# A change to a kernel

A Trainium2 kernel in raw Bass. Each change is traced through the code before it is run; then its result is given, and at the end why.

## The inputs

From the reference program:

~~~python
kernel_name = 'mk_sandwich_d1_jaxref_r4_a9d572'
~~~

The reference program's inputs, by name, type and shape:

~~~text
L0_attn_x: float32 [4, 512, 512]
L0_attn_W_xproj: float32 [96, 512]
L0_attn_W_dt: float32 [512, 64]
L0_attn_b_dt: float32 [512]
L0_attn_A_log: float32 [512, 16]
L0_attn_D_param: float32 [512]
L0_ffn_router_w: float32 [32, 512]
L0_ffn_e_bias: float32 [32]
L0_ffn_W_gate: float32 [32, 512, 256]
L0_ffn_W_up: float32 [32, 512, 256]
L0_ffn_W_down: float32 [32, 256, 512]
L0_ffn_shared_gate: float32 [512, 512]
L0_ffn_shared_up: float32 [512, 512]
L0_ffn_shared_down: float32 [512, 512]
~~~

## The kernel

This version passes the check below. Parts that the changes do not touch are left out, as marked.

~~~python
from contextlib import ExitStack
import concourse.bass as bass
from concourse import mybir
F32 = mybir.dt.float32
I32 = mybir.dt.int32
U32 = mybir.dt.uint32
ACT = mybir.ActivationFunctionType
ALU = mybir.AluOpType
AX_X = mybir.AxisListType.X
P = 128
B, L, D = 4, 512, 512
T = B * L
TT = L // P
DT = D // P
N = 16
R = 64
XE = R + 2 * N
E, K = 32, 4
NG, TKG = 8, 3
EG = E // NG
I = 256
IT = I // P
IS = 512
ST = IS // P
CAP = -(-T * 5 // (4 * E))
CAPW = 96
SLOTS = E * CAP
SCALE = 2.5
EPS = 1e-5
WE = DT * I * 2 + IT * D
WBUF = 4
DA_RING = 3
BC_RING = 4
POST_END = 20
BIG = 1.0e6
POST_WIDE = {6: ("lg", 0), **{8 + 2 * i: ("g", i) for i in range(ST)}, **{9 + 2 * i: ("u", i) for i in range(ST)},
             **{16 + i: ("dn", i) for i in range(TT)}}
FRONT_WIDE = {3: ("xdbl", 0)}
FRONT_DRAW = 5
POST_LIGHT = {**{(5, j): ("x2T", j) for j in range(4)}, (7, 0): ("sc", 0), (9, 1): ("mT", 0), (10, 0): ("pos", 0)}
FRONT_LIGHT = {**{(2, j): ("xnT", j) for j in range(4)}, **{(4, j): ("yi", j) for j in range(4)}, (6, 0): ("bc", 0)}
def beside(n, b):
    return ([("post", n + N, b - 2)] if b >= 2 and n + N < POST_END else []) + \
           ([("post", n, b - 1)] if b >= 1 else []) + ([("front", n, b + 1)] if b + 1 < B else [])
def slots_of_all():
    for n in range(N):
        for j in range(4):
            yield -1, n, j, [("front", n, 0)]
    for b in range(B):
        for n in range(N):
            for j in range(4):
                yield b, n, j, beside(n, b)
    for n in range(POST_END):
        for j in range(4):
            yield B, n, j, ([("post", n + N, B - 2)] if n + N < POST_END else []) + [("post", n, B - 1)]
def bank_turns():
    wide, light = [], []
    for _, _, j, pieces in slots_of_all():
        for piece, n, b in pieces:
# ... lines 60 to 68 left out
MISC = bank_turns()
def norm_order():
    return [("x", b) for b in range(B)] + [(what, b) for b in range(B) for what in ("y", "x1")] + \
        [("sum", b) for b in range(B)]
NORM = {u: i for i, u in enumerate(norm_order())}
def norm_place(what, b):
    return {"x": b, "sum": b, "y": B, "x1": B + 1}[what]
def sandwich(nc, x, wxT, wdT, b_dt, A_log, Dp, rwT, e_bias, wexp, sgT, suT, sdT, out):
    with ExitStack() as ctx:
        def sb(name, shape, dt=F32):
            return ctx.enter_context(nc.sbuf_tensor(name, shape, dt))
        def sem(name):
            return ctx.enter_context(nc.semaphore(name))
        x2_rows = nc.dram_tensor("x2_rows", [T + CAP, D], F32).ap()
        ffn_rows = nc.dram_tensor("ffn_rows", [T + CAP, D], F32).ap()
        slot_table = nc.dram_tensor("slot_table", [SLOTS, 2], I32).ap()
        b_rows = nc.dram_tensor("b_rows", [B, N, L], F32).ap()
        arena = sb("arena", [P, WBUF * WE + 4 * D + 2 * (DT + 2 * IT) * CAPW + 2 * D])
        used = [0]
        def cut(n):
            used[0] += n
            assert used[0] <= arena.shape[1]
            return arena[:, used[0] - n:used[0]]
# ... lines 92 to 96 left out
        wring = [arena[:, k * WE:(k + 1) * WE] for k in range(WBUF)]
# ... lines 98 to 104 left out
        xall = sb("xall", [P, B, TT, D])
        y = sb("y", [P, 2, TT, D])
        nrm = sb("nrm", [P, TT, D])
        onep = nrm
        xnT = [sb("xnT0", [P, DT, L]), xnT1]
        dxd = xnT
        tr = sb("tr", [P, DT, L])
# ... lines 112 to 119 left out
        ebias, dcol = sb("ebias", [P, E]), sb("dcol", [P, DT])
        bdt, nA = sb("bdt", [P, DT]), sb("nA", [P, DT, N])
        ident, mhalf = sb("ident", [P, P]), sb("mhalf", [P, TT])
        iota_e, tok, ones = sb("iota_e", [P, E]), sb("tok", [P, B * TT], I32), sb("ones", [E, L])
        stat, mv = sb("stat", [P, B + 2, TT, 6]), sb("mv", [P, B + 2, TT, 2])
        vpe, rstd = sb("vpe", [P, B + 2, TT]), sb("rstd", [P, B + 2, TT])
        shift = sb("shift", [P, B + 2, TT])
        lgT, score, scb = sb("lgT", [E, L]), sb("score", [P, TT, E]), sb("scb", [P, TT, E])
        pair, gs = sb("pair", [P, 5, TT * NG]), sb("gs", [P, TT * NG])
        top8, top8i, topf = sb("top8", [P, TT, 8]), sb("top8i", [P, TT, 8], U32), sb("topf", [P, TT, 8])
        geq, gmask = sb("geq", [P, TT, TKG, NG]), sb("gmask", [P, TT, NG])
        onehot, picked = sb("onehot", [P, TT, K, E]), sb("picked", [P, TT, K, E])
        mask, count, carry = sb("mask", [P, TT, E]), sb("count", [E, L]), sb("carry", [E, 1])
        wsel, wsum = sb("wsel", [P, TT, K]), sb("wsum", [P, TT])
        possel, over, dest = sb("possel", [P, TT, K]), sb("over", [P, TT, K]), sb("dest", [P, TT, K])
        desti = sb("desti", [P, 2, TT * K], I32)
        entry = sb("entry", [P, 2, TT, K, 2], I32)
        slots = sb("slots", [CAP, E, 2], I32)
        def bank(name):
            return ctx.enter_context(nc.psum_tensor(name, [P, 512], F32))[:, :]
# ... lines 140 to 152 left out
        dve_seq, pool_seq = sem("dve_seq"), sem("pool_seq")
# ... lines 154 to 157 left out
        log1p_ready, delta_ready, dxd_ready = sem("log1p_ready"), sem("delta_ready"), sem("dxd_ready")
        yn_ready, x1_ready, x2_ready = sem("yn_ready"), sem("x1_ready"), sem("x2_ready")
        x2_stored = sem("x2_stored")
        mask_ready, dest_ready = sem("mask_ready"), sem("dest_ready")
# ... lines 162 to 166 left out
        w_loaded = [sem(f"w_loaded{k}") for k in range(WBUF)]
# ... lines 168 to 174 left out
        def wait_full(eng, *u):
            k, turn = MISC[u]
            eng.wait_ge(misc_full[k], turn + 1)
            return ps_misc[k]
        def wait_taken(eng, *u):
            k, turn = MISC[u]
            eng.wait_ge(misc_taken[k], turn + 1)
        def taken(*u):
            return misc_taken[MISC[u][0]]
        def unit(b, n, j):
            return (b * N + n) * 4 + j
        block = ctx.enter_context(nc.Block())
        @block.sync
        def _(sp):
# ... lines 189 to 214 left out
            def front(n, b):
                if n == 4:
                    wait_taken(sp, "xdbl", b, 0)
                    sp.dma_start(b_rows[b], xdbl[R:R + N, :]).then_inc(b_stored, 16)
            def post(n, b):
                if n == 5:
                    sp.wait_ge(x2_ready, 4 * (b + 1))
                    sp.dma_start(x2_rows[b * L:(b + 1) * L, :].rearrange("(t p) d -> p t d", p=P), nrm[:]).then_inc(x2_stored, 16)
                if n >= 16:
                    k = b * TT + n - 16
                    wait_taken(sp, "dn", b, n - 16)
                    sp.dma_start(ffn_rows[k * P:(k + 1) * P, :], shout[:, k % 2]).then_inc(shared_stored[k % 2], 16)
            for b, n, j, pieces in slots_of_all():
                if j != 3:
                    continue
                if b == B and 4 <= n < 4 + WBUF:
                    sp.wait_ge(y_added, 4 * N * B)
                    sp.dma_start(wring[n - 4], wexp[n - 4]).then_inc(w_loaded[n - 4], 16)
                if b == B and n == 16:
                    for k in range(2):
                        sp.wait_ge(slots_written[k], 16 * TT * K * B // 2)
                    sp.dma_start(slots[:], slot_table.rearrange("(e c) k -> c e k", c=CAP)).then_inc(slots_loaded, 16)
# ... lines 237 to 255 left out
        def _(pe):
            def turn4(dst, full, src, width=P):
                for j in range(4):
                    k = src(j).shape[0]
                    last = nc.tensor.transpose(dst[0:src(j).shape[1], j * width:j * width + k], src(j), ident[0:k, 0:k])
                last.then_inc(full, 1)
            def open_bank(u):
                k, turn = MISC[u]
                if turn > 0:
                    pe.wait_ge(misc_taken[k], turn)
                return ps_misc[k], misc_full[k]
# ... lines 267 to 318 left out
            def turn_h(u):
                s, tt = divmod(u, 4)
                pe.wait_ge(h_ready, 4 * (s + 1))
                if u >= 2:
                    pe.wait_ge(y_added, u - 1)
                turn4(ps_ht[u % 2], ht_ready, lambda dt: h[:, s % 2, dt, tt * P:(tt + 1) * P])
            pe.wait_ge(pool_const, 2)
            pe.wait_ge(small_loaded, 16 * 7)
            for b, n, j, pieces in slots_of_all():
                u = unit(b, n, j) - 4
                if 0 <= u < 4 * N * B:
                    turn_h(u)
                for piece, m, c in pieces:
                    if m == 8 and piece == "post" and j == 0:
                        pe.wait_ge(shared_loaded, 16 * 3)
                    li = (POST_LIGHT if piece == "post" else FRONT_LIGHT).get((m, j))
                    if li:
# ... lines 336 to 386 left out
        def _(act):
            def take(u, dst, src, func=ACT.Copy, **kw):
                wait_full(act, *u)
                nc.scalar.activation(dst, src, func, **kw).then_inc(taken(*u), 1)
            def ps(*u):
                return ps_misc[MISC[u][0]]
            def exp_dA(u):
                (b, n), dt = divmod(u // 4, N), u % 4
                if n == 0 and dt == 0:
                    act.wait_ge(delta_ready, 4 * (b + 1))
                if u >= DA_RING:
                    act.wait_ge(h_ready, u - DA_RING + 1)
                nc.scalar.activation(ps_dA[u % DA_RING], delta[b % 2][:, dt, :], ACT.Exp, scale=nA[:, dt, n:n + 1]).then_inc(dA_ready, 1)
            def normalise(what, b, tt, rows, dst, done):
                place = norm_place(what, b)
                if tt == 0:
                    act.wait_ge(rstd_ready, NORM[what, b] + 1)
                nc.scalar.activation(dst, rows, ACT.Identity, bias=shift[:, place, tt:tt + 1], scale=rstd[:, place, tt:tt + 1]).then_inc(done, 1)
            def front(n, j, b):
                if n == 1:
                    if b >= 1 and j == 0:
                        act.wait_ge(log1p_ready, 4 * b)
                    normalise("x", b, j, xall[:, b, j], nrm[:, j, :], xn_ready)
                if n == 2:
                    if b >= 2 and j == 0:
                        act.wait_ge(dbx_ready, 4 * N * (b - 1))
                    take(("xnT", b, j), xnT[b % 2][:, j, :], ps("xnT", b, j))
                if n == 3:
                    wait_taken(act, "xnT", b, j)
                    nc.scalar.activation(tr[:, j, :], xnT[b % 2][:, j, :], ACT.Copy, scale=dcol[:, j:j + 1]).then_inc(xD_ready, 1)
                    if j == 3:
                        take(("xdbl", b, 0), xdbl[:, :], ps("xdbl", b, 0)[0:XE, :])
                if n == 4:
                    if b >= 2 and j == 0:
                        act.wait_ge(x1_ready, 4 * (b - 1))
                    if b == 1 and j == 0:
                        act.wait_ge(filled, 48)
                    take(("yi", b, j), y[:, b % 2, j], ps("yi", b, j))
                if n == 5:
                    wait_full(act, "draw", b, j)
                    nc.scalar.activation(soft[:, j], ps("draw", b, j), ACT.Abs, bias=bdt[:, j:j + 1]).then_inc(abs_ready, 1)
                    nc.scalar.activation(delta[b % 2][:, j, :], ps("draw", b, j), ACT.Relu, bias=bdt[:, j:j + 1]).then_inc(taken("draw", b, j), 1)
                if n == 6:
                    act.wait_ge(abs_ready, 4 * b + j + 1)
                    nc.scalar.activation(soft[:, j], soft[:, j], ACT.Exp, scale=-1.0).then_inc(exp_ready, 1)
                if n == 7:
                    act.wait_ge(exp_ready, 4 * b + j + 1)
                    if b >= 2 and j == 0:
                        act.wait_ge(x2_stored, 16 * (b - 1))
                        wait_full(act, "x2T", b - 2, 3)
                    nc.scalar.activation(onep[:, j, :], soft[:, j], ACT.Identity, bias=1.0).then_inc(onep_ready, 1)
                if n == 8 and j == 0:
                    for i in range(DT):
                        act.wait_ge(corr_ready, 4 * b + i + 1)
                        nc.scalar.activation(soft[:, i], soft[:, i], ACT.Ln, bias=1.0).then_inc(ln_ready, 1)
            def post(n, j, b):
                if n == 2:
                    normalise("y", b, j, y[:, b % 2, j], y[:, b % 2, j], yn_ready)
                if n == 4:
                    normalise("x1", b, j, xall[:, b, j], nrm[:, j, :], x2_ready)
                if n == 5:
                    take(("x2T", b, j), tr[:, j, :], ps("x2T", b, j))
                if (n, j) == (6, 3):
                    take(("lg", b, 0), lgT[:, :], ps("lg", b, 0)[0:E, :])
                if (n, j) == (7, 0):
                    take(("sc", b, 0), score[:, :, :].rearrange("p a e -> p (a e)"), ps("sc", b, 0)[:, 0:TT * E],
                         ACT.Exp, scale=-1.0)
                if n in (9, 11, 13, 15) and j == 0:
                    i = (n - 9) // 2
                    wait_full(act, "g", b, i)
                    if 4 * b + i >= 2:
                        wait_taken(act, "g", *divmod(4 * b + i - 2, 4))
                    nc.scalar.activation(th[:, i % 2], ps("g", b, i), ACT.Tanh, scale=0.5).then_inc(tanh_ready, 1)
                if n >= 16 and j == 3:
                    i = n - 16
                    k = b * TT + i
                    if k >= 2:
                        act.wait_ge(shared_stored[k % 2], 16 * (k // 2))
                    take(("dn", b, i), shout[:, k % 2], ps("dn", b, i))
# ... lines 466 to 480 left out
            def silu(q, r):
                act.wait_ge(gu_ready, q * 4 + (r + 3))
                act.wait_ge(hid_ready, q * 4 + (r + 1))
                nc.scalar.activation(sg[r % 2][:, :, :].rearrange("p a c -> p (a c)"), ps_gu[r % 2][:, 0:IT * CAPW], ACT.Silu).then_inc(silu_ready, 1)
# ... lines 485 to 516 left out
        @block.vector
        def _(dve):
            steps = [0]
            def then(ins):
                steps[0] += 1
                ins.then_inc(dve_seq, 1)
                dve.wait_ge(dve_seq, steps[0])
            def variance(what, b, tt, rows):
                place = norm_place(what, b)
                last = nc.vector.bn_stats(stat[:, place, tt, :], rows)
                if tt == TT - 1:
                    then(last)
                    for t in range(TT):
                        last = nc.vector.bn_aggr(mv[:, place, t, :], stat[:, place, t, :])
                    last.then_inc(var_ready, 1)
            def scan(u):
                s, dt = divmod(u, 4)
                dve.wait_ge(dA_ready, u + 1)
                dve.wait_ge(dbx_ready, u + 1)
                if s >= 2:
                    dve.wait_ge(ht_ready, 4 * (s - 1))
                nc.vector.tensor_tensor_scan(h[:, s % 2, dt], ps_dA[u % DA_RING], dbx[:, s % 2, dt, :], 0.0,
                                             ALU.mult, ALU.add).then_inc(h_ready, 1)
            def add_y(u):
                (b, n), tt = divmod(u // 4, N), u % 4
                dve.wait_ge(ht_ready, u + 1)
                if n == 0:
                    wait_taken(dve, "yi", b, tt)
                else:
                    dve.wait_ge(y_added, u - 3)
                nc.vector.scalar_tensor_tensor(out=y[:, b % 2, tt], in0=ps_ht[u % 2][:, :],
                                               scalar=bct[:, b % 2, tt, R + N + n:R + N + n + 1], in1=y[:, b % 2, tt],
                                               op0=ALU.mult, op1=ALU.add).then_inc(y_added, 1)
            def add_delta(b, i):
                dve.wait_ge(log1p_ready, 4 * b + i + 1)
                nc.vector.tensor_tensor(delta[b % 2][:, i, :], delta[b % 2][:, i, :], soft[:, i], ALU.add).then_inc(delta_ready, 1)
            def front(n, j, b):
                if b == 0 and n < B:
                    if j == 0:
                        dve.wait_ge(x_loaded[n], 16)
                    variance("x", n, j, xall[:, n, j, :])
                if (n, j) == (6, 1):
                    ps = wait_full(dve, "bc", b, 0)
                    nc.vector.tensor_copy(bct[:, b % 2].rearrange("p a e -> p (a e)"), ps[:, 0:TT * XE]).then_inc(taken("bc", b, 0), 1)
                if n == 7:
                    dve.wait_ge(onep_ready, 4 * b + j + 1)
                    nc.vector.scalar_tensor_tensor(out=onep[:, j], in0=onep[:, j], scalar=1.0, in1=soft[:, j],
                                                   op0=ALU.subtract, op1=ALU.subtract).then_inc(corr_ready, 1)
                if n == 8 and b == 0:
                    dve.wait_ge(ln_ready, j + 1)
                    nc.vector.tensor_tensor(soft[:, j], soft[:, j], onep[:, j], ALU.subtract).then_inc(log1p_ready, 1)
                    add_delta(b, j)
                    dve.wait_ge(delta_ready, j + 1)
                    nc.vector.tensor_tensor(dxd[b % 2][:, j, :], delta[b % 2][:, j, :], xnT[b % 2][:, j, :], ALU.mult).then_inc(dxd_ready, 1)
                if n == 9 and b > 0:
                    add_delta(b, j)
            def hidden_gate(b, i):
                dve.wait_ge(tanh_ready, 4 * b + i + 1)
                ps = ps_misc[MISC["g", b, i][0]]
                if b + 2 < B:
                    dve.wait_ge(delta_ready, 4 * (b + 2) + i + 1)
                nc.vector.scalar_tensor_tensor(out=hs[:, i], in0=th[:, i % 2], scalar=1.0, in1=ps[:, :],
                                               op0=ALU.add, op1=ALU.mult).then_inc(taken("g", b, i), 1)
            def hidden_up(b, i):
                wait_taken(dve, "g", b, i)
                ps = wait_full(dve, "u", b, i)
                nc.vector.scalar_tensor_tensor(out=hs[:, i], in0=hs[:, i], scalar=0.5, in1=ps[:, :],
                                               op0=ALU.mult, op1=ALU.mult).then_inc(taken("u", b, i), 1)
            def best8(rows):
                for tt in range(TT):
                    last = nc.vector.max(top8[:, tt, :], rows(tt))
                then(last)
                for tt in range(TT):
                    last = nc.vector.max_index(top8i[:, tt, :], top8[:, tt, :], rows(tt))
                then(last)
                then(nc.vector.tensor_copy(topf[:, :, :], top8i[:, :, :]))
            def tile32(a):
                return a[:, :, :].rearrange("p a (g m) -> p (a g) m", m=EG)
            def choose(b):
                wait_taken(dve, "sc", b, 0)
                then(nc.vector.tensor_scalar(score[:, :, :], score[:, :, :], 1.0, None, ALU.add))
                then(nc.vector.reciprocal(score[:, :, :], score[:, :, :]))
                then(nc.vector.tensor_tensor(scb[:, :, :], score[:, :, :], ebias[:, :].unsqueeze(1).to_broadcast([P, TT, E]), ALU.add))
                v = tile32(scb)
                nc.vector.tensor_tensor(pair[:, 0], v[:, :, 0], v[:, :, 1], ALU.max)
                nc.vector.tensor_tensor(pair[:, 1], v[:, :, 2], v[:, :, 3], ALU.max)
                nc.vector.tensor_tensor(pair[:, 2], v[:, :, 0], v[:, :, 1], ALU.add)
                then(nc.vector.tensor_tensor(pair[:, 3], v[:, :, 2], v[:, :, 3], ALU.add))
                nc.vector.tensor_tensor(pair[:, 4], pair[:, 0], pair[:, 1], ALU.add)
                then(nc.vector.tensor_tensor(gs[:, :], pair[:, 2], pair[:, 3], ALU.max))
                then(nc.vector.tensor_tensor(gs[:, :], gs[:, :], pair[:, 4], ALU.max))
                best8(lambda tt: gs[:, tt * NG:(tt + 1) * NG])
                then(nc.vector.tensor_tensor(geq[:, :, :, :], topf[:, :, 0:TKG].unsqueeze(3).to_broadcast([P, TT, TKG, NG]),
                                             iota_e[:, 0:NG].unsqueeze(1).unsqueeze(1).to_broadcast([P, TT, TKG, NG]), ALU.is_equal))
                then(nc.vector.tensor_reduce(gmask[:, :, :], geq[:, :, :, :].rearrange("p a k g -> p a g k"), AX_X, ALU.add))
                then(nc.vector.tensor_tensor(v, v, gmask[:, :, :].rearrange("p a g -> p (a g)").unsqueeze(2).to_broadcast([P, TT * NG, EG]), ALU.mult))
                then(nc.vector.tensor_scalar(scb[:, :, :], scb[:, :, :], 0.0, None, ALU.add))
                best8(lambda tt: scb[:, tt, :])
                then(nc.vector.tensor_tensor(onehot[:, :, :, :], topf[:, :, 0:K].unsqueeze(3).to_broadcast([P, TT, K, E]),
                                             iota_e[:, :].unsqueeze(1).unsqueeze(1).to_broadcast([P, TT, K, E]), ALU.is_equal))
                nc.vector.tensor_reduce(mask[:, :, :], onehot[:, :, :, :].rearrange("p a k e -> p a e k"), AX_X, ALU.add).then_inc(mask_ready, 1)
                then(nc.vector.tensor_tensor(picked[:, :, :, :], onehot[:, :, :, :], score[:, :, :].unsqueeze(2).to_broadcast([P, TT, K, E]), ALU.mult))
                then(nc.vector.tensor_reduce(wsel[:, :, :], picked[:, :, :, :], AX_X, ALU.add))
                then(nc.vector.tensor_reduce(wsum[:, :], wsel[:, :, :], AX_X, ALU.add))
                then(nc.vector.tensor_scalar(wsum[:, :], wsum[:, :], 1e-20, None, ALU.add))
                then(nc.vector.reciprocal(wsum[:, :], wsum[:, :]))
                then(nc.vector.tensor_tensor(wsel[:, :, :], wsel[:, :, :], wsum[:, :].unsqueeze(2).to_broadcast([P, TT, K]), ALU.mult))
            def queue(b):
                ps = wait_full(dve, "mT", b, 0)
                nc.vector.tensor_tensor_scan(count[:, :], ones[:, :], ps[0:E, :], carry[:, 0:1], ALU.mult, ALU.add).then_inc(taken("mT", b, 0), 1)
                wait_taken(dve, "mT", b, 0)
                then(nc.vector.tensor_copy(carry[:, :], count[:, L - 1:L]))
            def destine(b):
                k = b % 2
                ps = wait_full(dve, "pos", b, 0)
                nc.vector.tensor_tensor(picked[:, :, :, :], onehot[:, :, :, :],
                                        ps[:, 0:TT * E].rearrange("p (a e) -> p a e", a=TT).unsqueeze(2).to_broadcast([P, TT, K, E]),
                                        ALU.mult).then_inc(taken("pos", b, 0), 1)
                wait_taken(dve, "pos", b, 0)
                then(nc.vector.tensor_reduce(possel[:, :, :], picked[:, :, :, :], AX_X, ALU.add))
                then(nc.vector.tensor_scalar(over[:, :, :], possel[:, :, :], float(CAP), BIG, ALU.is_gt, ALU.mult))
                then(nc.vector.tensor_tensor(over[:, :, :], over[:, :, :], possel[:, :, :], ALU.add))
                then(nc.vector.scalar_tensor_tensor(out=dest[:, :, :], in0=topf[:, :, 0:K], scalar=float(CAP), in1=over[:, :, :],
                                                    op0=ALU.mult, op1=ALU.add))
                if b >= 2:
                    dve.wait_ge(slots_written[k], 16 * TT * K * (b // 2))
                nc.vector.tensor_scalar(desti[:, k, :], dest[:, :, :].rearrange("p a k -> p (a k)"), -1.0, None, ALU.add)
                nc.vector.tensor_scalar(entry[:, k, :, :, 1].bitcast(F32), wsel[:, :, :], SCALE, None, ALU.mult)
                nc.vector.tensor_copy(entry[:, k, :, :, 0], tok[:, b * TT:(b + 1) * TT].unsqueeze(2).to_broadcast([P, TT, K])).then_inc(dest_ready, 1)
            def add_x(b, tt):
                dve.wait_ge(yn_ready, 4 * b + tt + 1)
                nc.vector.tensor_tensor(xall[:, b, tt], xall[:, b, tt], y[:, b % 2, tt], ALU.add).then_inc(x1_ready, 1)
            def post(n, j, b):
                if n == 1:
                    if j == 0:
                        dve.wait_ge(y_added, 4 * N * (b + 1))
                    variance("y", b, j, y[:, b % 2, j])
                if n == 2 and j > 0:
                    add_x(b, j - 1)
                if n == 3:
                    if j == 0:
                        add_x(b, 3)
                    dve.wait_ge(x1_ready, 4 * b + (4 if j else 3))
                    variance("x1", b, j, xall[:, b, j])
                if (n, j) == (8, 0):
                    choose(b)
                if (n, j) == (9, 2):
                    queue(b)
                if (n, j) == (10, 1):
                    destine(b)
                if n in (9, 11, 13, 15) and j == 1:
                    hidden_gate(b, (n - 9) // 2)
                if n in (10, 12, 14, 16) and j == 0:
                    hidden_up(b, (n - 10) // 2)
            nc.vector.memset(carry[:, :], 0.0)
            nc.vector.memset(ones[:, :], 1.0).then_inc(dve_const, 1)
            nc.vector.memset(y[0:CAP, 1, 0, :], 0.0).then_inc(dve_const, 1)
            for b, n, j, pieces in slots_of_all():
                if (b, n, j) == (-1, 1, 0):
                    dve.wait_ge(nA_exp, 1)
                    nc.vector.tensor_scalar(nA[:, :, :], nA[:, :, :], -1.0, None, ALU.mult).then_inc(nA_ready, 1)
                    dve.wait_ge(pool_const, 7)
                u = unit(b, n, j)
                if 0 <= u < 4 * N * B:
                    scan(u)
                if 0 <= u - 4 < 4 * N * B:
                    add_y(u - 4)
                for piece, m, c in pieces:
                    (front if piece == "front" else post)(m, j, c)
# ... lines 686 to 706 left out
        def _(pool):
            steps = [0]
            def then(ins):
                steps[0] += 1
                ins.then_inc(pool_seq, 1)
                pool.wait_ge(pool_seq, steps[0])
            def root(what, b):
                place = norm_place(what, b)
                pool.wait_ge(var_ready, NORM[what, b] + 1)
                then(nc.gpsimd.tensor_scalar(vpe[:, place, :], mv[:, place, :, 1], EPS, None, ALU.add))
                then(nc.gpsimd.tensor_tensor(rstd[:, place, :], vpe[:, place, :], mhalf[:, :], ALU.pow))
                then(nc.gpsimd.tensor_tensor(vpe[:, place, :], mv[:, place, :, 0], rstd[:, place, :], ALU.mult))
                nc.gpsimd.tensor_scalar(shift[:, place, :], vpe[:, place, :], -1.0, None, ALU.mult).then_inc(rstd_ready, 1)
            def times_b(u):
                s, dt = divmod(u, 4)
                b, n = divmod(s, N)
                if n == 0:
                    pool.wait_ge(dxd_ready, 4 * b + dt + 1)
                if dt == 0:
                    pool.wait_ge(b_spread[s % BC_RING], 16 * (s // BC_RING + 1))
                if s >= 2:
                    pool.wait_ge(h_ready, u - 7)
                nc.gpsimd.tensor_tensor(dbx[:, s % 2, dt, :], dxd[b % 2][:, dt, :], bcb[:, s % BC_RING], ALU.mult).then_inc(dbx_ready, 1)
            def front(n, j, b):
                if b == 0 and n < B and j == 3:
                    root("x", n)
                if n == 8 and b > 0:
                    pool.wait_ge(ln_ready, 4 * b + j + 1)
                    nc.gpsimd.tensor_tensor(soft[:, j], soft[:, j], onep[:, j], ALU.subtract).then_inc(log1p_ready, 1)
                if n == 10 and b > 0:
                    pool.wait_ge(delta_ready, 4 * b + j + 1)
                    nc.gpsimd.tensor_tensor(dxd[b % 2][:, j, :], delta[b % 2][:, j, :], xnT[b % 2][:, j, :], ALU.mult).then_inc(dxd_ready, 1)
            def post(n, j, b):
                if (n, j) == (1, 3):
                    root("y", b)
                if (n, j) == (3, 3):
                    root("x1", b)
                if n >= 12 and j % 2 == 0:
                    k, i = b % 2, 2 * (n - 12) + j // 2
                    if i == 0:
                        pool.wait_ge(dest_ready, b + 1)
                        if b == 0:
                            pool.wait_ge(filled, 48)
                    nc.gpsimd.indirect_dma_start(
                        out=slot_table, out_offset=bass.IndirectOffsetOnAxis(ap=desti[:, k, i:i + 1].bitcast(U32), axis=0),
                        in_=entry[:, k, i // K, i % K, :], in_offset=None, bounds_check=SLOTS - 1,
                        oob_is_err=False).then_inc(slots_written[k], 16)
# ... lines 754 to 802 left out
def kernel(L0_attn_x, L0_attn_W_xproj, L0_attn_W_dt, L0_attn_b_dt, L0_attn_A_log, L0_attn_D_param, L0_ffn_router_w,
# ... lines 804 to 808 left out
    def by_partition(w):
        w = np.asarray(w)
        e, rows, cols = w.shape
        return w.reshape(e, rows // 128, 128, cols).transpose(0, 2, 1, 3).reshape(e, 128, -1)
# ... lines 813 to 828 left out
    for name, a in arrays.items():
        a = np.ascontiguousarray(a)
        in_map[f"in_{name}"] = a
        args[name] = nc.dram_tensor(f"in_{name}", a.shape, mb.dt.from_np(a.dtype), kind="ExternalInput").ap()
    args["out"] = nc.dram_tensor("out_0", (B, L, D), F32, kind="ExternalOutput").ap()
# ... lines 834 to 837 left out
~~~

## The check

Each version is built for the chip and then run in the instruction-level simulator with its race detector on. The run must end, and the outputs must be finite and agree with the reference within bounds. A version can fail by a data race, a semaphore race, a deadlock, NaN or inf, wrong values, a read of memory that it has not written, or a refusal by the build. The simulator fills memory that was never written with NaN and refuses most reads of bytes that still belong to an earlier tile. The race detector takes semaphore waits and drains, with what follows from them, as order. Queue order serves between TensorE's matmuls and transposes, except in the row-tile case below; on another engine it does not order a compute instruction's write after an earlier compute instruction's read, whatever the distance. It also counts as data races, when nothing orders them, two engines on one PSUM bank and 32-partition quadrant, reads included; two matmuls from different row tiles of one tiling mode into one bank and quadrant; and two Pool instructions in which different Q7 cores both read or both write the same 16 partitions, the cores being counted from each operand's start partition. A wait on an engine's compute instruction covers its earlier compute instructions. Most reads of SBUF or PSUM bytes last written under another tensor's name are refused, padding included.

## Change 1, to the kernel above

~~~diff
--- before.py
+++ after.py
@@ -31,14 +31,14 @@
 WBUF = 4
 DA_RING = 3
 BC_RING = 4
-POST_END = 20
+POST_END = 22
 BIG = 1.0e6
-POST_WIDE = {6: ("lg", 0), **{8 + 2 * i: ("g", i) for i in range(ST)}, **{9 + 2 * i: ("u", i) for i in range(ST)},
-             **{16 + i: ("dn", i) for i in range(TT)}}
+POST_WIDE = {8: ("lg", 0), **{10 + 2 * i: ("g", i) for i in range(ST)}, **{11 + 2 * i: ("u", i) for i in range(ST)},
+             **{18 + i: ("dn", i) for i in range(TT)}}
 FRONT_WIDE = {3: ("xdbl", 0)}
-FRONT_DRAW = 5
-POST_LIGHT = {**{(5, j): ("x2T", j) for j in range(4)}, (7, 0): ("sc", 0), (9, 1): ("mT", 0), (10, 0): ("pos", 0)}
-FRONT_LIGHT = {**{(2, j): ("xnT", j) for j in range(4)}, **{(4, j): ("yi", j) for j in range(4)}, (6, 0): ("bc", 0)}
+FRONT_DRAW = 6
+POST_LIGHT = {**{(7, j): ("x2T", j) for j in range(4)}, (9, 0): ("sc", 0), (11, 1): ("mT", 0), (12, 0): ("pos", 0)}
+FRONT_LIGHT = {**{(2, j): ("xnT", j) for j in range(4)}, **{(5, j): ("yi", j) for j in range(4)}, (6, 0): ("bc", 0)}
 def beside(n, b):
     return ([("post", n + N, b - 2)] if b >= 2 and n + N < POST_END else []) + \
            ([("post", n, b - 1)] if b >= 1 else []) + ([("front", n, b + 1)] if b + 1 < B else [])
@@ -105,7 +105,7 @@
         xall = sb("xall", [P, B, TT, D])
         y = sb("y", [P, 2, TT, D])
         nrm = sb("nrm", [P, TT, D])
-        onep = nrm
+        onep = sb("onep", [P, DT, L])
         xnT = [sb("xnT0", [P, DT, L]), xnT1]
         dxd = xnT
         tr = sb("tr", [P, DT, L])
@@ -120,16 +120,17 @@
         ebias, dcol = sb("ebias", [P, E]), sb("dcol", [P, DT])
         bdt, nA = sb("bdt", [P, DT]), sb("nA", [P, DT, N])
         ident, mhalf = sb("ident", [P, P]), sb("mhalf", [P, TT])
-        iota_e, tok, ones = sb("iota_e", [P, E]), sb("tok", [P, B * TT], I32), sb("ones", [E, L])
+        iota_e, tok, ones = sb("iota_e", [P, E]), sb("tok", [P, B * TT], I32), sb("ones", [E, 1])
         stat, mv = sb("stat", [P, B + 2, TT, 6]), sb("mv", [P, B + 2, TT, 2])
         vpe, rstd = sb("vpe", [P, B + 2, TT]), sb("rstd", [P, B + 2, TT])
         shift = sb("shift", [P, B + 2, TT])
-        lgT, score, scb = sb("lgT", [E, L]), sb("score", [P, TT, E]), sb("scb", [P, TT, E])
+        count, score, scb = sb("count", [E, L]), sb("score", [P, TT, E]), sb("scb", [P, TT, E])
         pair, gs = sb("pair", [P, 5, TT * NG]), sb("gs", [P, TT * NG])
         top8, top8i, topf = sb("top8", [P, TT, 8]), sb("top8i", [P, TT, 8], U32), sb("topf", [P, TT, 8])
         geq, gmask = sb("geq", [P, TT, TKG, NG]), sb("gmask", [P, TT, NG])
         onehot, picked = sb("onehot", [P, TT, K, E]), sb("picked", [P, TT, K, E])
-        mask, count, carry = sb("mask", [P, TT, E]), sb("count", [E, L]), sb("carry", [E, 1])
+        mask, carry = sb("mask", [P, TT, E]), sb("carry", [E, 1])
+        lgT = count
         wsel, wsum = sb("wsel", [P, TT, K]), sb("wsum", [P, TT])
         possel, over, dest = sb("possel", [P, TT, K]), sb("over", [P, TT, K]), sb("dest", [P, TT, K])
         desti = sb("desti", [P, 2, TT * K], I32)
@@ -217,20 +218,20 @@
                     wait_taken(sp, "xdbl", b, 0)
                     sp.dma_start(b_rows[b], xdbl[R:R + N, :]).then_inc(b_stored, 16)
             def post(n, b):
-                if n == 5:
+                if n == 7:
                     sp.wait_ge(x2_ready, 4 * (b + 1))
                     sp.dma_start(x2_rows[b * L:(b + 1) * L, :].rearrange("(t p) d -> p t d", p=P), nrm[:]).then_inc(x2_stored, 16)
-                if n >= 16:
-                    k = b * TT + n - 16
-                    wait_taken(sp, "dn", b, n - 16)
+                if n >= 18:
+                    k = b * TT + n - 18
+                    wait_taken(sp, "dn", b, n - 18)
                     sp.dma_start(ffn_rows[k * P:(k + 1) * P, :], shout[:, k % 2]).then_inc(shared_stored[k % 2], 16)
             for b, n, j, pieces in slots_of_all():
                 if j != 3:
                     continue
-                if b == B and 4 <= n < 4 + WBUF:
+                if b == B and 8 <= n < 8 + WBUF:
                     sp.wait_ge(y_added, 4 * N * B)
-                    sp.dma_start(wring[n - 4], wexp[n - 4]).then_inc(w_loaded[n - 4], 16)
-                if b == B and n == 16:
+                    sp.dma_start(wring[n - 8], wexp[n - 8]).then_inc(w_loaded[n - 8], 16)
+                if b == B and n == 18:
                     for k in range(2):
                         sp.wait_ge(slots_written[k], 16 * TT * K * B // 2)
                     sp.dma_start(slots[:], slot_table.rearrange("(e c) k -> c e k", c=CAP)).then_inc(slots_loaded, 16)
@@ -329,7 +330,7 @@
                 if 0 <= u < 4 * N * B:
                     turn_h(u)
                 for piece, m, c in pieces:
-                    if m == 8 and piece == "post" and j == 0:
+                    if m == 10 and piece == "post" and j == 0:
                         pe.wait_ge(shared_loaded, 16 * 3)
                     li = (POST_LIGHT if piece == "post" else FRONT_LIGHT).get((m, j))
                     if li:
@@ -392,8 +393,8 @@
                 return ps_misc[MISC[u][0]]
             def exp_dA(u):
                 (b, n), dt = divmod(u // 4, N), u % 4
-                if n == 0 and dt == 0:
-                    act.wait_ge(delta_ready, 4 * (b + 1))
+                if n == 0:
+                    act.wait_ge(delta_ready, 4 * b + dt + 1)
                 if u >= DA_RING:
                     act.wait_ge(h_ready, u - DA_RING + 1)
                 nc.scalar.activation(ps_dA[u % DA_RING], delta[b % 2][:, dt, :], ACT.Exp, scale=nA[:, dt, n:n + 1]).then_inc(dA_ready, 1)
@@ -404,8 +405,8 @@
                 nc.scalar.activation(dst, rows, ACT.Identity, bias=shift[:, place, tt:tt + 1], scale=rstd[:, place, tt:tt + 1]).then_inc(done, 1)
             def front(n, j, b):
                 if n == 1:
-                    if b >= 1 and j == 0:
-                        act.wait_ge(log1p_ready, 4 * b)
+                    if b >= 2 and j == 0:
+                        act.wait_ge(x2_stored, 16 * (b - 1))
                     normalise("x", b, j, xall[:, b, j], nrm[:, j, :], xn_ready)
                 if n == 2:
                     if b >= 2 and j == 0:
@@ -416,49 +417,50 @@
                     nc.scalar.activation(tr[:, j, :], xnT[b % 2][:, j, :], ACT.Copy, scale=dcol[:, j:j + 1]).then_inc(xD_ready, 1)
                     if j == 3:
                         take(("xdbl", b, 0), xdbl[:, :], ps("xdbl", b, 0)[0:XE, :])
-                if n == 4:
+                if n == 5:
                     if b >= 2 and j == 0:
                         act.wait_ge(x1_ready, 4 * (b - 1))
                     if b == 1 and j == 0:
                         act.wait_ge(filled, 48)
                     take(("yi", b, j), y[:, b % 2, j], ps("yi", b, j))
-                if n == 5:
+                if n == 6:
                     wait_full(act, "draw", b, j)
                     nc.scalar.activation(soft[:, j], ps("draw", b, j), ACT.Abs, bias=bdt[:, j:j + 1]).then_inc(abs_ready, 1)
                     nc.scalar.activation(delta[b % 2][:, j, :], ps("draw", b, j), ACT.Relu, bias=bdt[:, j:j + 1]).then_inc(taken("draw", b, j), 1)
-                if n == 6:
+                if n == 7:
                     act.wait_ge(abs_ready, 4 * b + j + 1)
                     nc.scalar.activation(soft[:, j], soft[:, j], ACT.Exp, scale=-1.0).then_inc(exp_ready, 1)
-                if n == 7:
+                if n == 8:
                     act.wait_ge(exp_ready, 4 * b + j + 1)
-                    if b >= 2 and j == 0:
-                        act.wait_ge(x2_stored, 16 * (b - 1))
-                        wait_full(act, "x2T", b - 2, 3)
+                    if b >= 1 and j == 0:
+                        act.wait_ge(log1p_ready, 4 * b)
                     nc.scalar.activation(onep[:, j, :], soft[:, j], ACT.Identity, bias=1.0).then_inc(onep_ready, 1)
-                if n == 8 and j == 0:
+                if n == 9 and j == 0:
                     for i in range(DT):
                         act.wait_ge(corr_ready, 4 * b + i + 1)
                         nc.scalar.activation(soft[:, i], soft[:, i], ACT.Ln, bias=1.0).then_inc(ln_ready, 1)
             def post(n, j, b):
-                if n == 2:
+                if n == 3:
                     normalise("y", b, j, y[:, b % 2, j], y[:, b % 2, j], yn_ready)
-                if n == 4:
+                if n == 6:
+                    if b >= 1 and j == 0:
+                        act.wait_ge(x2_stored, 16 * b)
                     normalise("x1", b, j, xall[:, b, j], nrm[:, j, :], x2_ready)
-                if n == 5:
+                if n == 7:
                     take(("x2T", b, j), tr[:, j, :], ps("x2T", b, j))
-                if (n, j) == (6, 3):
+                if (n, j) == (8, 3):
                     take(("lg", b, 0), lgT[:, :], ps("lg", b, 0)[0:E, :])
-                if (n, j) == (7, 0):
+                if (n, j) == (9, 0):
                     take(("sc", b, 0), score[:, :, :].rearrange("p a e -> p (a e)"), ps("sc", b, 0)[:, 0:TT * E],
                          ACT.Exp, scale=-1.0)
-                if n in (9, 11, 13, 15) and j == 0:
-                    i = (n - 9) // 2
+                if n in (11, 13, 15, 17) and j == 0:
+                    i = (n - 11) // 2
                     wait_full(act, "g", b, i)
                     if 4 * b + i >= 2:
                         wait_taken(act, "g", *divmod(4 * b + i - 2, 4))
                     nc.scalar.activation(th[:, i % 2], ps("g", b, i), ACT.Tanh, scale=0.5).then_inc(tanh_ready, 1)
-                if n >= 16 and j == 3:
-                    i = n - 16
+                if n >= 18 and j == 3:
+                    i = n - 18
                     k = b * TT + i
                     if k >= 2:
                         act.wait_ge(shared_stored[k % 2], 16 * (k // 2))
@@ -517,9 +519,11 @@
         @block.vector
         def _(dve):
             steps = [0]
-            def then(ins):
+            def step(ins):
                 steps[0] += 1
                 ins.then_inc(dve_seq, 1)
+            def then(ins):
+                step(ins)
                 dve.wait_ge(dve_seq, steps[0])
             def variance(what, b, tt, rows):
                 place = norm_place(what, b)
@@ -558,17 +562,17 @@
                 if (n, j) == (6, 1):
                     ps = wait_full(dve, "bc", b, 0)
                     nc.vector.tensor_copy(bct[:, b % 2].rearrange("p a e -> p (a e)"), ps[:, 0:TT * XE]).then_inc(taken("bc", b, 0), 1)
-                if n == 7:
+                if n == 8:
                     dve.wait_ge(onep_ready, 4 * b + j + 1)
                     nc.vector.scalar_tensor_tensor(out=onep[:, j], in0=onep[:, j], scalar=1.0, in1=soft[:, j],
                                                    op0=ALU.subtract, op1=ALU.subtract).then_inc(corr_ready, 1)
-                if n == 8 and b == 0:
+                if n == 9 and b == 0:
                     dve.wait_ge(ln_ready, j + 1)
                     nc.vector.tensor_tensor(soft[:, j], soft[:, j], onep[:, j], ALU.subtract).then_inc(log1p_ready, 1)
                     add_delta(b, j)
                     dve.wait_ge(delta_ready, j + 1)
                     nc.vector.tensor_tensor(dxd[b % 2][:, j, :], delta[b % 2][:, j, :], xnT[b % 2][:, j, :], ALU.mult).then_inc(dxd_ready, 1)
-                if n == 9 and b > 0:
+                if n == 10 and b > 0:
                     add_delta(b, j)
             def hidden_gate(b, i):
                 dve.wait_ge(tanh_ready, 4 * b + i + 1)
@@ -582,48 +586,78 @@
                 ps = wait_full(dve, "u", b, i)
                 nc.vector.scalar_tensor_tensor(out=hs[:, i], in0=hs[:, i], scalar=0.5, in1=ps[:, :],
                                                op0=ALU.mult, op1=ALU.mult).then_inc(taken("u", b, i), 1)
-            def best8(rows):
+            def best8(part, rows):
+                if part == 2:
+                    step(nc.vector.tensor_copy(topf[:, :, :], top8i[:, :, :]))
+                    return
                 for tt in range(TT):
-                    last = nc.vector.max(top8[:, tt, :], rows(tt))
-                then(last)
-                for tt in range(TT):
-                    last = nc.vector.max_index(top8i[:, tt, :], top8[:, tt, :], rows(tt))
-                then(last)
-                then(nc.vector.tensor_copy(topf[:, :, :], top8i[:, :, :]))
+                    last = nc.vector.max(top8[:, tt, :], rows(tt)) if part == 0 else \
+                        nc.vector.max_index(top8i[:, tt, :], top8[:, tt, :], rows(tt))
+                step(last)
             def tile32(a):
                 return a[:, :, :].rearrange("p a (g m) -> p (a g) m", m=EG)
-            def choose(b):
-                wait_taken(dve, "sc", b, 0)
-                then(nc.vector.tensor_scalar(score[:, :, :], score[:, :, :], 1.0, None, ALU.add))
-                then(nc.vector.reciprocal(score[:, :, :], score[:, :, :]))
-                then(nc.vector.tensor_tensor(scb[:, :, :], score[:, :, :], ebias[:, :].unsqueeze(1).to_broadcast([P, TT, E]), ALU.add))
+            def choose(b, stage):
                 v = tile32(scb)
-                nc.vector.tensor_tensor(pair[:, 0], v[:, :, 0], v[:, :, 1], ALU.max)
-                nc.vector.tensor_tensor(pair[:, 1], v[:, :, 2], v[:, :, 3], ALU.max)
-                nc.vector.tensor_tensor(pair[:, 2], v[:, :, 0], v[:, :, 1], ALU.add)
-                then(nc.vector.tensor_tensor(pair[:, 3], v[:, :, 2], v[:, :, 3], ALU.add))
-                nc.vector.tensor_tensor(pair[:, 4], pair[:, 0], pair[:, 1], ALU.add)
-                then(nc.vector.tensor_tensor(gs[:, :], pair[:, 2], pair[:, 3], ALU.max))
-                then(nc.vector.tensor_tensor(gs[:, :], gs[:, :], pair[:, 4], ALU.max))
-                best8(lambda tt: gs[:, tt * NG:(tt + 1) * NG])
-                then(nc.vector.tensor_tensor(geq[:, :, :, :], topf[:, :, 0:TKG].unsqueeze(3).to_broadcast([P, TT, TKG, NG]),
-                                             iota_e[:, 0:NG].unsqueeze(1).unsqueeze(1).to_broadcast([P, TT, TKG, NG]), ALU.is_equal))
-                then(nc.vector.tensor_reduce(gmask[:, :, :], geq[:, :, :, :].rearrange("p a k g -> p a g k"), AX_X, ALU.add))
-                then(nc.vector.tensor_tensor(v, v, gmask[:, :, :].rearrange("p a g -> p (a g)").unsqueeze(2).to_broadcast([P, TT * NG, EG]), ALU.mult))
-                then(nc.vector.tensor_scalar(scb[:, :, :], scb[:, :, :], 0.0, None, ALU.add))
-                best8(lambda tt: scb[:, tt, :])
-                then(nc.vector.tensor_tensor(onehot[:, :, :, :], topf[:, :, 0:K].unsqueeze(3).to_broadcast([P, TT, K, E]),
-                                             iota_e[:, :].unsqueeze(1).unsqueeze(1).to_broadcast([P, TT, K, E]), ALU.is_equal))
-                nc.vector.tensor_reduce(mask[:, :, :], onehot[:, :, :, :].rearrange("p a k e -> p a e k"), AX_X, ALU.add).then_inc(mask_ready, 1)
-                then(nc.vector.tensor_tensor(picked[:, :, :, :], onehot[:, :, :, :], score[:, :, :].unsqueeze(2).to_broadcast([P, TT, K, E]), ALU.mult))
-                then(nc.vector.tensor_reduce(wsel[:, :, :], picked[:, :, :, :], AX_X, ALU.add))
-                then(nc.vector.tensor_reduce(wsum[:, :], wsel[:, :, :], AX_X, ALU.add))
-                then(nc.vector.tensor_scalar(wsum[:, :], wsum[:, :], 1e-20, None, ALU.add))
-                then(nc.vector.reciprocal(wsum[:, :], wsum[:, :]))
-                then(nc.vector.tensor_tensor(wsel[:, :, :], wsel[:, :, :], wsum[:, :].unsqueeze(2).to_broadcast([P, TT, K]), ALU.mult))
+                if stage == 0:
+                    wait_taken(dve, "sc", b, 0)
+                elif stage < 23:
+                    dve.wait_ge(dve_seq, steps[0])
+                if stage == 0:
+                    step(nc.vector.tensor_scalar(score[:, :, :], score[:, :, :], 1.0, None, ALU.add))
+                elif stage == 1:
+                    step(nc.vector.reciprocal(score[:, :, :], score[:, :, :]))
+                elif stage == 2:
+                    step(nc.vector.tensor_tensor(scb[:, :, :], score[:, :, :], ebias[:, :].unsqueeze(1).to_broadcast([P, TT, E]), ALU.add))
+                elif stage == 3:
+                    nc.vector.tensor_tensor(pair[:, 0], v[:, :, 0], v[:, :, 1], ALU.max)
+                    nc.vector.tensor_tensor(pair[:, 1], v[:, :, 2], v[:, :, 3], ALU.max)
+                    nc.vector.tensor_tensor(pair[:, 2], v[:, :, 0], v[:, :, 1], ALU.add)
+                    step(nc.vector.tensor_tensor(pair[:, 3], v[:, :, 2], v[:, :, 3], ALU.add))
+                elif stage == 4:
+                    nc.vector.tensor_tensor(pair[:, 4], pair[:, 0], pair[:, 1], ALU.add)
+                    step(nc.vector.tensor_tensor(gs[:, :], pair[:, 2], pair[:, 3], ALU.max))
+                elif stage == 5:
+                    step(nc.vector.tensor_tensor(gs[:, :], gs[:, :], pair[:, 4], ALU.max))
+                elif stage == 6:
+                    best8(0, lambda tt: gs[:, tt * NG:(tt + 1) * NG])
+                elif stage == 7:
+                    best8(1, lambda tt: gs[:, tt * NG:(tt + 1) * NG])
+                elif stage == 8:
+                    best8(2, lambda tt: gs[:, tt * NG:(tt + 1) * NG])
+                elif stage == 9:
+                    step(nc.vector.tensor_tensor(geq[:, :, :, :], topf[:, :, 0:TKG].unsqueeze(3).to_broadcast([P, TT, TKG, NG]),
+                        iota_e[:, 0:NG].unsqueeze(1).unsqueeze(1).to_broadcast([P, TT, TKG, NG]), ALU.is_equal))
+                elif stage == 10:
+                    step(nc.vector.tensor_reduce(gmask[:, :, :], geq[:, :, :, :].rearrange("p a k g -> p a g k"), AX_X, ALU.add))
+                elif stage == 11:
+                    step(nc.vector.tensor_tensor(v, v, gmask[:, :, :].rearrange("p a g -> p (a g)").unsqueeze(2).to_broadcast([P, TT * NG, EG]), ALU.mult))
+                elif stage == 12:
+                    step(nc.vector.tensor_scalar(scb[:, :, :], scb[:, :, :], 0.0, None, ALU.add))
+                elif stage == 13:
+                    best8(0, lambda tt: scb[:, tt, :])
+                elif stage == 14:
+                    best8(1, lambda tt: scb[:, tt, :])
+                elif stage == 15:
+                    best8(2, lambda tt: scb[:, tt, :])
+                elif stage == 16:
+                    step(nc.vector.tensor_tensor(onehot[:, :, :, :], topf[:, :, 0:K].unsqueeze(3).to_broadcast([P, TT, K, E]),
+                        iota_e[:, :].unsqueeze(1).unsqueeze(1).to_broadcast([P, TT, K, E]), ALU.is_equal))
+                elif stage == 17:
+                    nc.vector.tensor_reduce(mask[:, :, :], onehot[:, :, :, :].rearrange("p a k e -> p a e k"), AX_X, ALU.add).then_inc(mask_ready, 1)
+                    step(nc.vector.tensor_tensor(picked[:, :, :, :], onehot[:, :, :, :], score[:, :, :].unsqueeze(2).to_broadcast([P, TT, K, E]), ALU.mult))
+                elif stage == 18:
+                    step(nc.vector.tensor_reduce(wsel[:, :, :], picked[:, :, :, :], AX_X, ALU.add))
+                elif stage == 19:
+                    step(nc.vector.tensor_reduce(wsum[:, :], wsel[:, :, :], AX_X, ALU.add))
+                elif stage == 20:
+                    step(nc.vector.tensor_scalar(wsum[:, :], wsum[:, :], 1e-20, None, ALU.add))
+                elif stage == 21:
+                    step(nc.vector.reciprocal(wsum[:, :], wsum[:, :]))
+                elif stage == 22:
+                    step(nc.vector.tensor_tensor(wsel[:, :, :], wsel[:, :, :], wsum[:, :].unsqueeze(2).to_broadcast([P, TT, K]), ALU.mult))
             def queue(b):
                 ps = wait_full(dve, "mT", b, 0)
-                nc.vector.tensor_tensor_scan(count[:, :], ones[:, :], ps[0:E, :], carry[:, 0:1], ALU.mult, ALU.add).then_inc(taken("mT", b, 0), 1)
+                nc.vector.tensor_tensor_scan(count[:, :], ones[:, :].to_broadcast([E, L]), ps[0:E, :], carry[:, 0:1], ALU.mult, ALU.add).then_inc(taken("mT", b, 0), 1)
                 wait_taken(dve, "mT", b, 0)
                 then(nc.vector.tensor_copy(carry[:, :], count[:, L - 1:L]))
             def destine(b):
@@ -646,28 +680,31 @@
             def add_x(b, tt):
                 dve.wait_ge(yn_ready, 4 * b + tt + 1)
                 nc.vector.tensor_tensor(xall[:, b, tt], xall[:, b, tt], y[:, b % 2, tt], ALU.add).then_inc(x1_ready, 1)
+            def at(n, j):
+                return (n - 9) * 4 + j
             def post(n, j, b):
                 if n == 1:
                     if j == 0:
                         dve.wait_ge(y_added, 4 * N * (b + 1))
                     variance("y", b, j, y[:, b % 2, j])
-                if n == 2 and j > 0:
+                if n == 3 and j > 0:
                     add_x(b, j - 1)
-                if n == 3:
+                if n == 4:
                     if j == 0:
                         add_x(b, 3)
                     dve.wait_ge(x1_ready, 4 * b + (4 if j else 3))
                     variance("x1", b, j, xall[:, b, j])
-                if (n, j) == (8, 0):
-                    choose(b)
-                if (n, j) == (9, 2):
+                if 1 <= at(n, j) <= 8:
+                    choose(b, 3 * at(n, j) - 2)
+                    choose(b, 3 * at(n, j) - 1)
+                if (n, j) == (11, 2):
                     queue(b)
-                if (n, j) == (10, 1):
+                if (n, j) == (12, 1):
                     destine(b)
-                if n in (9, 11, 13, 15) and j == 1:
-                    hidden_gate(b, (n - 9) // 2)
-                if n in (10, 12, 14, 16) and j == 0:
-                    hidden_up(b, (n - 10) // 2)
+                if n in (11, 13, 15, 17) and j == 1:
+                    hidden_gate(b, (n - 11) // 2)
+                if n in (12, 14, 16, 18) and j == 0:
+                    hidden_up(b, (n - 12) // 2)
             nc.vector.memset(carry[:, :], 0.0)
             nc.vector.memset(ones[:, :], 1.0).then_inc(dve_const, 1)
             nc.vector.memset(y[0:CAP, 1, 0, :], 0.0).then_inc(dve_const, 1)
@@ -679,6 +716,9 @@
                 u = unit(b, n, j)
                 if 0 <= u < 4 * N * B:
                     scan(u)
+                for piece, m, c in pieces:
+                    if piece == "post" and 1 <= at(m, j) <= 8:
+                        choose(c, 3 * at(m, j) - 3)
                 if 0 <= u - 4 < 4 * N * B:
                     add_y(u - 4)
                 for piece, m, c in pieces:
@@ -730,19 +770,19 @@
             def front(n, j, b):
                 if b == 0 and n < B and j == 3:
                     root("x", n)
-                if n == 8 and b > 0:
+                if n == 9 and b > 0:
                     pool.wait_ge(ln_ready, 4 * b + j + 1)
                     nc.gpsimd.tensor_tensor(soft[:, j], soft[:, j], onep[:, j], ALU.subtract).then_inc(log1p_ready, 1)
-                if n == 10 and b > 0:
+                if n == 11 and b > 0:
                     pool.wait_ge(delta_ready, 4 * b + j + 1)
                     nc.gpsimd.tensor_tensor(dxd[b % 2][:, j, :], delta[b % 2][:, j, :], xnT[b % 2][:, j, :], ALU.mult).then_inc(dxd_ready, 1)
             def post(n, j, b):
-                if (n, j) == (1, 3):
+                if (n, j) == (2, 2):
                     root("y", b)
-                if (n, j) == (3, 3):
+                if (n, j) == (5, 2):
                     root("x1", b)
-                if n >= 12 and j % 2 == 0:
-                    k, i = b % 2, 2 * (n - 12) + j // 2
+                if n >= 14 and j % 2 == 0:
+                    k, i = b % 2, 2 * (n - 14) + j // 2
                     if i == 0:
                         pool.wait_ge(dest_ready, b + 1)
                         if b == 0:
~~~

### Trace

1. Hunks in order.
- Constants: POST_END becomes 22. Post entries shift by two pieces, the draw moves to front 6, and yi moves to front 5.
- `onep` gets its own [P, DT, L] buffer instead of aliasing `nrm`. `ones` shrinks to [E, 1], and `lgT` becomes an alias of `count`.
- SP: the x2 store moves to post 7, the ffn store to post 18 and later, weight loads to n 8..11, and the slot table load to n 18.
- PE: the `shared_loaded` wait moves to piece 10.
- ACT `exp_dA`: the `delta_ready` wait is made per dt.
- ACT front 1: the `log1p_ready` wait is replaced by `x2_stored` >= 16*(b-1) for b >= 2. `log1p_ready` moves to front 8, where the `x2_stored` and x2T waits go away.
- ACT post: pieces shift, and post 6 gains `x2_stored` >= 16*b for b >= 1.
- DVE: `step` is split from `then`, `choose` is cut into 23 stages, and `queue` takes a broadcast `ones`. Pieces shift, and one stage goes between scan and add_y.
- Pool: the roots, soft/dxd work and scatters shift.

2. Schedule. `beside(n, b)` gives, in block b, post n+N of b-2, post n of b-1 and front n of b+1. Post n+N exists for n < 6 now. Block -1 runs front(n, 0), and block 0 runs front(n, 1). Block 1 runs post(n, 0) and front(n, 2), block 2 runs post(n, 1) and front(n, 3), and block 3 runs post(n, 2) with no front. Both pieces in block 1 carry the same n.

3. `onep` and `ones`. `onep` adds 4*512*4 = 8192 bytes per partition. `ones` gives back 2044, and merging `lgT` with `count` gives back 2048. The total cannot be formed because several allocations are left out. `onep` is written by ACT at front 8 before DVE reads it under `onep_ready`. `ones` is memset by DVE and read through a zero-step view by DVE, which is a legal SBUF operand.

4. `lgT = count`. ACT writes it at post (8, 3). DVE's previous scan and carry copy ran at (11, 2) of the earlier batch. Is ACT ordered after them? ACT waits on g units of that batch, taken by DVE at n 13 and 15, and a wait on an engine's compute instruction covers its earlier compute instructions. PE's read of `count` is covered by DVE's `wait_full` on pos before those. The logits transposes into sc read `lgT` and fill before `choose`, and `queue` overwrites it at n 11 after waiting on sc. The alias is ordered.

5. `choose` staging. At (9, 1) `at` is 1: stage 0 goes between scan and add_y, then stages 1 and 2. At (11, 0) `at` is 8, giving stages 21, 22 and 23. Stage 23 matches no branch and does not wait. Every stage from 1 to 22 starts with `dve.wait_ge(dve_seq, steps[0])`, so each read follows a completed write. Stage 0 waits on sc, taken by ACT at (9, 0). Stage 17 falls at `at` 6, (10, 2), and raises `mask_ready` before mT at (11, 1). `destine` at (12, 1) rewrites `picked` after stage 18's reader was waited on by stage 19. Stage 22's `wsel` write is covered by the `then` calls of `queue` and `destine` before `entry` reads it. No fault here.

6. Front 5 to 9 in block -1, b = 0. ACT's draw at 6 feeds abs, exp at 7 and onep at 8. DVE makes the correction at 8, so ACT's wait for `corr_ready` 4 at (9, 0) refers to DVE work of n = 8. DVE at 9 waits on `ln_ready`. For batch 0 the `exp_dA` wait for dt needs `delta_ready` dt+1, which is what its operand needs. Nothing waits on itself. The placement of the draw's matmuls and the bank turns is in lines left out (`bank_turns`, `wide`, `light`), so it is not judged.

7. `nrm` and the store. ACT in front 1:
`if b >= 2 and j == 0: act.wait_ge(x2_stored, 16 * (b - 1))`.
Which stores have been issued by then? The increments are in SP's `post`: `if n == 7: sp.wait_ge(x2_ready, 4 * (b + 1))`, then the DMA with `.then_inc(x2_stored, 16)`.
- b = 0 and 1: no wait, in blocks -1 and 0. This is sound, because no x2 has been stored or written.
- b = 2: block 1, n = 1, threshold 16. The first 16 comes from post(7, 0), which SP issues in block 1 at n = 7 after `x2_ready` >= 4.
- `x2_ready` is raised only by ACT's `normalise("x1", b, j, xall[:, b, j], nrm[:, j, :], x2_ready)` at post 6, so for batch 0 in block 1, n = 6, j 0..3.

8. Can ACT reach n = 6 of block 1 while waiting at n = 1? Its stream is in program order, and the wait stands before everything of later slots. The Trainium skill page on PSUM calls ScalarE's queue strict FIFO, so nothing later overtakes. ACT waits for 16, SP waits for `x2_ready` 4, and `x2_ready` 4 needs ACT's four later activations. The cycle is closed.

9. Could another increment of `x2_stored` rescue it? The old code waited for 16*(b-1) at front 7 of b >= 2, two pieces after store 5 of batch b-2, and that was the guard before `onep` overwrote `nrm`. Had some hidden increment already supplied that 16, the guard would not have covered the store and the passing code would have raced. So one 16 per stored batch is the count, and it starts at 0. The new post 6 wait agrees: 16*b for batch b means stores 0..b-1. At front 1 of batch 2 the number of stores issued is zero, against a threshold of one. ACT's main loop is partly left out, but the printed functions take (n, j, b) from the common `slots_of_all` order, and bank turns are counted in that order too.

10. For b = 3 the same happens in block 2: threshold 32, with only batch 0 stored by n = 1. The old wait had the store two pieces earlier in the same block. Moving it from front 7 to front 1 with the same number put it before its producer.

11. Other new waits. Post 6 with b = 1 (block 2) needs 16, from block 1, which is fine on its own. `log1p_ready` 4*b at front 8 refers to the previous batch's n = 9, finished a block earlier. Weight loads at n 8..11 wait on `y_added` for all units, which add_y reaches in block B, n = 0. Pool's root("y") at (2, 2) precedes ACT's post 3, and root("x1") at (5, 2) precedes post 6. These close.

12. Weighing. No race or bad read was found in blocks -1 and 0. The circular wait in block 1 at n = 1, ACT -> `x2_stored` -> SP -> `x2_ready` -> ACT, exists on every schedule. The forecast is a run that stops there with ACT waiting for 16 while the semaphore holds 0.

Verdict before the run: it deadlocks (chance of passing: 3 in 100).

### Result

The version deadlocked.

~~~text
DeadlockException: Deadlock detected!
simulate(): machine quiescent with 10 timeline(s) still parked — deadlock:
  Core 0: ACT waits for SP, SP waits for ACT.
  The program has branches, so an instruction said to be still to come may never run.
  Core 0: ACT is stuck at I-3215 (EventSemaphore, just before kernel.py:405): x2_stored (Sem144) is 0 and must be >= 16. SP I-128 (DMACopy, kernel.py:223) would add 16, but comes 4 instructions after I-120, where SP is stuck; 3 more instructions would add to it.
  Core 0: SP is stuck at I-120 (DMACopy, kernel.py:219): misc_taken0 (Sem123) is 5 and must be >= 6. ACT I-3265 (Activation, kernel.py:391) would add 1, but comes 29 instructions after I-3215, where ACT is stuck; 30 more instructions would add to it.
  Core 0: DVE is stuck at I-4695 (EventSemaphore, just before kernel.py:542): dA_ready (Sem110) is 71 and must be >= 72. ACT I-3218 (Activation, kernel.py:400) would add 1, but comes 2 instructions after I-3215, where ACT is stuck; 184 more instructions would add to it.
  Core 0: PL is stuck at I-6903 (TensorScalarPtr, kernel.py:756): var_ready (Sem128) is 4 and must be >= 5. DVE I-4705 (BNStatsAggregate, kernel.py:534) would add 1, but co
~~~

## Trying a fix

Steps 7, 8 and 10 found it: ACT stands at I-3215 with `x2_stored` 0 of 16. SP is parked earlier than step 8 says, at I-120 on `misc_taken0` (5 of 6). Front b needs only the b - 2 stores of earlier blocks. Post 6 already counts correctly.

~~~diff
--- before.py
+++ after.py
@@ -406,6 +406,6 @@
             def front(n, j, b):
                 if n == 1:
-                    if b >= 2 and j == 0:
-                        act.wait_ge(x2_stored, 16 * (b - 1))
+                    if b >= 3 and j == 0:
+                        act.wait_ge(x2_stored, 16 * (b - 2))
                     normalise("x", b, j, xall[:, b, j], nrm[:, j, :], xn_ready)
                 if n == 2:
~~~

Front 1 of batch 2 finds `nrm` never stored and needs no wait; batch 3, in block 2, waits for 16, from batch 0's store in block 1. PE's x2T reads were awaited by ACT's own takes at post 7. Post 6 guards the later overwrites with 16 * b. The remaining risk is a second fault in blocks 1 to 4, not yet run, likely in the bank turns or arena aliases that are left out. Chance of passing: 83 in 100.

The patched version passed the check.

The run confirms the recount: all blocks end with values in bounds, though the patched version was not run on a chip. It cures the fault: batch 3 still waits for batch 0's store before ACT overwrites `nrm`, and batch 2 has no store to wait for. Nothing of the change is given up, and no other printed wait needs mending. Hunks that no run tested alone are not proven.

## Why change 1 failed

A wait in one engine's in-order stream can be met only if its producer does not depend on work that comes later in that stream. The rule comes from the code and the message.

Before the change, `16 * (b - 1)` stood at front 7, after the store at post 5 of the same block.

A chip would hang too, since the Trainium skill page on debugging hangs names unsatisfiable semaphore waits as a cause.

The trace in hindsight. The forecast was right. Steps 7, 8 and 10 decided it.

Step 8 is false in "SP waits for `x2_ready` 4". SP is parked at the xdbl wait, four instructions before the store, and the `x2_ready` wait lies further on. The cycle closes there as well, because that xdbl activation too comes after ACT's wait.

Step 4 is false in "taken by DVE at n 13 and 15". Before the next `lgT` write, ACT waits for g units 0 and 1, which DVE takes at n 11 and 13. The take at (13, 1) follows `queue` and `destine`, so the alias is still ordered.

Step 6 left bank turns unjudged, and step 9 allowed for unseen ACT lines. The message confirms that the count was 0, and the patched version's pass means that the check found no second fault behind it.

To carry over. When a guard on a shared buffer moves to an earlier piece of a software pipeline, recount how many producer increments can have been issued by that piece, and check whether the producer depends on later work of the waiting engine.
